# A change to a kernel

A Trainium2 kernel in raw Bass. Each change is traced through the code before it is run; then its result is given, and at the end why.

## The inputs

From the reference program:

~~~python
kernel_name = 'mk_adj_resnorm_d4_adj_r2_1ef789'
~~~

The reference program's inputs, by name, type and shape:

~~~text
x: float32 [4096, 128]
adj: float32 [4096, 4096]
L0_gnn_W1: float32 [128, 128]
L0_gnn_f1: float32 [4096]
L0_gnn_W2: float32 [128, 128]
L0_gnn_f2: float32 [4096]
L1_gnn_weight: float32 [256, 128]
L2_gnn_W_msg: float32 [128, 128]
L2_gnn_b_msg: float32 [128]
L2_gnn_W_q: float32 [128, 128]
L2_gnn_W_k: float32 [128, 128]
L2_gnn_gate_bias: float32 []
L2_gnn_W_upd: float32 [256, 128]
L2_gnn_b_upd: float32 [128]
L2_gnn_ln_gamma: float32 [128]
L2_gnn_ln_beta: float32 [128]
L3_gnn_W: float32 [128, 128]
L3_gnn_b: float32 [128]
~~~

## The kernel

This version passes the check below.

~~~python
from collections import namedtuple
from contextlib import ExitStack
import concourse.bass as bass
from concourse import mybir
P = 128
N = 4096
F = 128
NB = N // P
CH = 1024
NC = N // CH
CB = CH // P
SJ = 2
STEPS = NB // SJ
LOADS = 5
RING = 4
BANK = 512
HALVES = CH // BANK
HB = CB // HALVES
PASSES = 8
GATED = 6
AHEAD = 4
LONE_LOGITS = 5
A_EXP = 10
G_EXP = 12
Y_EXP = [3, -2, 0, -5, 5, 2, 5, 5]
Q_EXP, K_EXP = -3, 4
LN_EPS = 1e-5
RSQRT_GUESS = 0x5F3759DF
G_RING = 4
NEWTON = 3
ALU = mybir.AluOpType
ACT = mybir.ActivationFunctionType
AX = mybir.AxisListType.X
F32 = mybir.dt.float32
F16 = mybir.dt.float16
UP, DOWN = [0, 1, 2, 3], [3, 2, 1, 0]
ORDER = {0: UP, 1: UP, 2: DOWN, 3: UP, 4: DOWN, 5: UP, 6: UP, 7: UP, 8: DOWN}
WHOLE = (1, 7)
HALF = (2, 3, 4, 5, 8)
AHEAD_OF = (1, 2, 3, 4, 7)
LATE = (4,)
SAVED_IN = {(2, 0): 1, (3, 0): 1, (3, 1): 1, (2, 3): 2, (1, 3): 2, (0, 3): 2, (0, 2): 2, (1, 0): 3, (2, 1): 3,
            (3, 2): 3, (1, 2): 4, (0, 1): 4, (3, 3): 3, (2, 2): 3, (1, 1): 4, (0, 0): 4}
SQUARE_SLOTS = 4
GATED_ORDER = {0: [1, 2, 0, 3], 1: [0, 2, 3, 1], 2: [0, 1, 3, 2], 3: [0, 1, 2, 3]}
PER_CHUNK = {
    "rows": {0: 1, 1: 1, 2: 1, 3: 1, 4: 2, 5: 5, 6: 1, 7: 2, 8: 2},
    "x_T": {4: 1, 5: 1},
    "relu_z": {2: 1},
    "val": {1: 1, 3: 1, 4: 1, 5: 1, 6: 1},
    "nonlin": {6: 1, 7: 1, 8: 1},
    "swished": {7: 1, 8: 1},
    "resid": {6: 1, 8: 1},
    "ln": {4: 1, 5: 1, 6: 2, 8: 1},
    "msg": {5: 1},
    "qk": {5: 2},
}
def nth(stage, p, k, run=0):
    per = PER_CHUNK[stage]
    return NC * sum(n for q, n in per.items() if q < p) + per[p] * k + run + 1
OWN, BOTH, TAIL = "own", "own and next, step by step", "own, then next"
GROUP = STEPS // NC
Block = namedtuple("Block", "p k i j mode")
def blocks_of(p):
    o = ORDER[p]
    both, last = (BOTH, TAIL) if p in AHEAD_OF else (OWN, OWN)
    if p == GATED:
        at = [(k, j, OWN) for k in range(NC) for j in GATED_ORDER[k]]
    elif p in WHOLE:
        at = [(0, 0, OWN), (0, 1, OWN), (0, 2, OWN), (1, 1, OWN), (0, 3, OWN), (1, 2, OWN), (1, 3, OWN), (1, 0, both),
              (2, 2, OWN), (2, 3, OWN), (2, 0, both), (2, 1, both), (3, 3, OWN), (3, 0, both), (3, 1, both),
              (3, 2, last)]
    else:
        at = [(1, 1, OWN), (0, 0, OWN), (1, 0, OWN if p in LATE else last), (2, 2, OWN), (2, 0, both), (2, 1, both),
              (3, 3, OWN), (3, 0, both), (3, 1, both), (3, 2, last)]
        if p - 1 in LATE:
            at.insert(3, (2, 3, OWN))
    return [Block(p, k, o[k], o[j], mode) for k, j, mode in at]
Step = namedtuple("Step", "n p k i j0")
Unit = namedtuple("Unit", "step use s first last")
def plan():
    steps, units = [], []
    for p in range(1, PASSES + 1):
        for b in blocks_of(p):
            group = [Step(len(steps) + t, p, b.k, b.i, (b.j * GROUP + t) * SJ) for t in range(GROUP)]
            steps += group
            if p == GATED:
                units += [(st, "own", s) for st in group for s in range(SJ)]
            elif b.mode == BOTH:
                units += [(st, use, None) for st in group for use in ("own", "next")]
            else:
                units += [(st, "own", None) for st in group]
                if b.mode == TAIL:
                    units += [(st, "next", None) for st in group]
    key = [(st.p, st.k, use) for st, use, _ in units]
    first, last = {}, {}
    for n, x in enumerate(key):
        first.setdefault(x, n)
        last[x] = n
    return steps, [Unit(st, use, s, first[x] == n, last[x] == n) for n, ((st, use, s), x) in enumerate(zip(units, key))]
STREAM, UNITS = plan()
FIRST_USE, LAST_USE, SUM_DONE = {}, {}, {}
for _n, _u in enumerate(UNITS):
    FIRST_USE.setdefault(_u.step.n, _n)
    LAST_USE[_u.step.n] = _n
    SUM_DONE[_u.step.p, _u.step.k, _u.use] = _n
PLAIN_BEFORE = [sum(st.p != GATED for st in STREAM[:n]) for n in range(len(STREAM) + 1)]
GATED_FROM = PLAIN_BEFORE.index(PLAIN_BEFORE[-1] - sum(st.p > GATED for st in STREAM))
SQUARED = [st.n for st in STREAM if SAVED_IN.get((st.i, st.j0 * P // CH)) == st.p]
SQUARED_BEFORE = [sum(n < m for n in SQUARED) for m in range(len(STREAM) + 1)]
SAVED = sorted((p, k) for p, k, use in SUM_DONE if use == "next")
LAST_GATED = 10 + GATED
LENGTH = {0: 1, 1: 4, 2: 3, 3: 3, 4: 7, 5: 10, 6: 23, 7: 4, 8: 9, LAST_GATED: 14}
def timing(p, k):
    return LAST_GATED if (p, k) == (GATED, NC - 1) else p
def epilogues():
    out = [(0, k, k) for k in range(NC)]
    for p in range(1, PASSES + 1):
        for k in range(NC):
            q, kk, before = out[-1]
            out.append((p, k, max(SUM_DONE[p, k, "own"] + 1, before + LENGTH[timing(q, kk)])))
    return out[:-1]
EPILOGUES = epilogues()
def epilogue_by_unit():
    at = {}
    for p, k in SAVED:
        at.setdefault(SUM_DONE[p, k, "next"] + 1, []).append((p, k, "save"))
    for p, k, start in EPILOGUES:
        for t in range(LENGTH[timing(p, k)] + 1):
            at.setdefault(start + t, []).append((p, k, t))
    return at
DUE_AT = epilogue_by_unit()
THE_END = max(DUE_AT)
def build(nc, adj, x, xt, W1, f1, W2, f2, Wcat, W_msg, b_msg, W_qT, W_kT, gate_bias, W_upd, b_upd, ln_g,
          ln_b, W3, b3, out):
    with ExitStack() as ctx:
        def sb(name, shape, dt=F32):
            return ctx.enter_context(nc.sbuf_tensor(name, shape, dt))
        def sem(name):
            return ctx.enter_context(nc.semaphore(name))
        a_ring = sb("a_ring", [P, LOADS, SJ, CH])
        a_hi = sb("a_hi", [P, RING, SJ, CH], F16)
        a_lo = sb("a_lo", [P, RING, SJ, CH], F16)
        y_hi = sb("y_hi", [P, 2, N], F16)
        y_lo = sb("y_lo", [P, 2, N], F16)
        x_rows = sb("x_rows", [P, NB, F])
        x_T = sb("x_T", [P, N])
        squares = sb("squares", [P, SQUARE_SLOTS, SJ * CH])
        qT_hi, qT_lo, kT_hi, kT_lo = [squares[:, t, :].bitcast(F16) for t in range(SQUARE_SLOTS)]
        gates = sb("gates", [P, G_RING, CH])
        z_T = sb("z_T", [P, CH])
        val = sb("val", [P, CB, F])
        tmp = sb("tmp", [P, CB, F])
        tmp_T = tmp[:, :, :].rearrange("p b f -> p (b f)")
        xn = sb("xn", [P, CB, F])
        xn_T = xn[:, :, :].rearrange("p b f -> p (b f)")
        bn = sb("bn", [P, CB, 6])
        moments = sb("moments", [P, CB, 2])
        stats = sb("stats", [P, 3, CB])
        ident = sb("ident", [P, P])
        w1, w2, w3 = sb("w1", [P, F]), sb("w2", [P, F]), sb("w3", [P, F])
        wcat, wupd = sb("wcat", [P, 2, F]), sb("wupd", [P, 2, F])
        wmsg, w_qk = sb("wmsg", [P, F]), sb("w_qk", [P, F])
        wqT, wkT = tmp[:, 0, :], tmp[:, 1, :]
        f1c, f2c = sb("f1c", [P, NB]), sb("f2c", [P, NB])
        bmsg, gbias, b3c = sb("bmsg", [P, 1]), sb("gbias", [P, 1]), sb("b3c", [P, 1])
        bupd, gam, bet = sb("bupd", [P, F]), sb("gam", [P, F]), sb("bet", [P, F])
        acc = ctx.enter_context(nc.psum_tensor("acc", [P, 2, CH], F32))
        spare = ctx.enter_context(nc.psum_tensor("spare", [P, CH], F32))
        rows = ctx.enter_context(nc.psum_tensor("rows", [P, CB, F], F32))
        s_small = sem("small_loaded")
        s_w1, s_x = sem("w1_loaded"), sem("x_loaded")
        s_xt = [sem(f"xt_loaded{i}") for i in range(NC)]
        s_a = [sem(f"a_loaded{i}") for i in range(LOADS)]
        s_id0, s_id = sem("ident_zero"), sem("ident_ready")
        s_ahi, s_alo, s_unit = sem("a_hi_ready"), sem("a_lo_ready"), sem("unit_multiplied")
        s_lg, s_pr = sem("logits_ready"), sem("probs_ready")
        s_save = sem("squares_to_save")
        s_stored = [sem(f"squares_stored{i}") for i in range(SQUARE_SLOTS)]
        s_g, s_glo = sem("gates_ready"), sem("g_lo_ready")
        s_ghi = sem("g_hi_ready")
        s_rows, s_xT = sem("rows_written"), sem("x_T_saved")
        s_zt, s_val, s_nl, s_sw = sem("z_T_ready"), sem("val_ready"), sem("nonlinearity_done"), sem("swish_done")
        s_res = sem("residual_added")
        s_bn, s_moments, s_var = sem("ln_bn"), sem("ln_moments"), sem("ln_var")
        s_scaled, s_ln = sem("ln_gain_applied"), sem("ln_done")
        s_guess, s_newton = sem("ln_guess"), sem("ln_newton")
        s_yhi, s_y = sem("y_hi_ready"), sem("y_ready")
        s_saved, s_zrelu = sem("next_sums_saved"), sem("z_T_relu_done")
        s_wqk_product, s_wqk = sem("w_qk_product"), sem("w_qk_ready")
        s_msg, s_qkhi, s_qk = sem("m_T_ready"), sem("qk_hi_ready"), sem("qk_ready")
        s_half, s_out, s_last_out = sem("half_of_last_multiplied"), sem("out_stored"), sem("last_halves_stored")
        saved_squares = nc.dram_tensor("saved_squares", (NC, STEPS, P, SJ, CH), F32, kind="Internal").ap()
        small = [(w2[:], W2), (w3[:], W3), (wmsg[:], W_msg), (wqT, W_qT),
                 (wkT, W_kT), (wcat[:, :, :], Wcat.rearrange("(t k) n -> k t n", t=2)),
                 (wupd[:, :, :], W_upd.rearrange("(t k) n -> k t n", t=2)), (f1c[:], f1), (f2c[:], f2),
                 (bmsg[:], b_msg.rearrange("(k a) -> k a", a=1)), (gbias[:], gate_bias.partition_broadcast(P)),
                 (bupd[:], b_upd.partition_broadcast(P)), (gam[:], ln_g.partition_broadcast(P)),
                 (bet[:], ln_b.partition_broadcast(P)), (b3c[:], b3.rearrange("(k a) -> k a", a=1))]
        SMALL = 16 * len(small)
        def blk(t, b):
            return t[:, b * P:(b + 1) * P]
        def over_blocks(v):
            return v[:, :].unsqueeze(1).to_broadcast([P, CB, F])
        def over_features(v):
            return v.unsqueeze(2).to_broadcast([P, CB, F])
        def normalised(p, k, run=0):
            return xn[:, :, :] if p == GATED and run == 0 else x_chunk(p, k)
        def x_chunk(p, k):
            i = ORDER[p][k]
            return x_rows[:, i * CB:(i + 1) * CB, :]
        def x_T_chunk(p, k):
            i = ORDER[p][k]
            return x_T[:, i * CH:(i + 1) * CH]
        def y_chunk(y, p, k):
            i = ORDER[p][k]
            return y[:, p % 2, i * CH:(i + 1) * CH]
        def flat(v):
            return v.rearrange("p b f -> p (b f)")
        def y_ready(p, j):
            return NC * p + ORDER[p].index(j) + 1
        def epilogue(stages, since, until):
            for n in range(since, until + 1):
                for p, k, t in DUE_AT.get(n, []):
                    for stage in stages.get(timing(p, k), {}).get(t, []):
                        stage(p, k)
            return max(since, until + 1)
        def freed(st):
            return LAST_USE[st.n - RING] + 1 if st.n >= RING else 0
        def loaded(st):
            return a_ring[:, st.n % LOADS, :, :]
        def slot(t, st):
            return t[:, st.n % RING, :, :]
        def half(v, h):
            return v[:, h * HB:(h + 1) * HB, :]
        def half_T(v, h):
            return v[:, h * BANK:(h + 1) * BANK]
        def last(stage, n):
            return nth(stage, PASSES, NC - 1) - 1 + n
        def part(i):
            return gates[:, i, :]
        def gated_index(st, s):
            return (st.n - GATED_FROM) * SJ + s
        def square_slot(st):
            return SQUARED_BEFORE[st.n] % SQUARE_SLOTS
        def slot_free(u):
            before = STREAM[GATED_FROM + u // SJ - RING]
            return LAST_USE[before.n] + 1 - (SJ - 1 - u % SJ if before.p == GATED else 0)
        def in_idle_sums(u):
            return u % NB >= LONE_LOGITS and (u - LONE_LOGITS) % 2 == 0
        def logits_of(u):
            return acc[:, (u // NB + 1) % 2, :] if in_idle_sums(u) else spare[:, :]
        def logits_before(u):
            v = u - 1
            while v >= 0 and in_idle_sums(v) != in_idle_sums(u):
                v -= 1
            return v if in_idle_sums(u) is False or v // NB == u // NB else -1
        def takes_over(p, k):
            return (p - 1, NC - 1 - k) in SAVED
        def back(p):
            return 2.0 ** -((G_EXP if p == GATED else A_EXP) + Y_EXP[p - 1])
        def buffers_free(eng, p, k):
            if p == PASSES and k:
                eng.wait_ge(s_ln, nth("ln", p, k - 1))
            else:
                eng.wait_ge(s_y, NC * p + k)
            if p in (4, 5) and (p, k) != (4, 0):
                q, kk = (p, k - 1) if k else (p - 1, NC - 1)
                eng.wait_ge(s_xT, nth("x_T", q, kk))
        def y_source(p, k):
            if p in (0, 2, 5, 7):
                return flat(rows[:, :, :])
            return flat(val[:, :, :]) if p in (1, 3) else flat(normalised(p, k, 1))
        block = ctx.enter_context(nc.Block())
        @block.sync
        def _(sp):
            def load(st):
                if st.n >= LOADS:
                    before = STREAM[st.n - LOADS]
                    if before.p == GATED:
                        sp.wait_ge(s_g, gated_index(before, SJ - 1) + 1)
                    else:
                        sp.wait_ge(s_alo, PLAIN_BEFORE[before.n] + 1)
                        if before.n in SQUARED:
                            sp.wait_ge(s_save, SQUARED_BEFORE[before.n] + 1)
                source = adj
                if st.p == GATED:
                    source = saved_squares
                    if st.n == GATED_FROM:
                        for t in range(SQUARE_SLOTS):
                            sp.wait_ge(s_stored[t], 16 * len(SQUARED) // SQUARE_SLOTS)
                sp.dma_start(loaded(st), source[st.i, st.j0 // SJ]).then_inc(s_a[st.n % LOADS], 16)
                if st.n >= LOADS and before.n in SQUARED:
                    sp.dma_start(saved_squares[before.i, before.j0 // SJ],
                                 squares[:, square_slot(before), :].rearrange("p (s c) -> p s c", s=SJ)
                                 ).then_inc(s_stored[square_slot(before)], 16)
            for ic in range(NC):
                sp.dma_start(x_T[:, ic * CH:(ic + 1) * CH], xt[:, ic * CH:(ic + 1) * CH]).then_inc(s_xt[ic], 16)
                load(STREAM[ic])
            for st in STREAM[NC:]:
                load(st)
            for h in range(HALVES):
                sp.wait_ge(s_ln, last("ln", h + 1))
                first = ORDER[PASSES][NC - 1] * CB + h * HB
                sp.dma_start(out[:, first:first + HB, :], x_rows[:, first:first + HB, :]).then_inc(s_last_out, 16)
            sp.wait_ge(s_out, 16 * (NC - 1))
            sp.wait_ge(s_last_out, 16 * HALVES)
        @block.tensor
        def _(pe):
            def transposes(source):
                for b in range(CB):
                    last = pe.transpose(rows[:, b, :], source(b), ident[:, :])
                last.then_inc(s_rows, 1)
            def by_node(*terms):
                for b in range(CB):
                    for t, (left, right) in enumerate(terms):
                        last = pe.matmul(rows[:, b, :], blk(left, b), right, start=(t == 0), stop=(t == len(terms) - 1))
                last.then_inc(s_rows, 1)
            def by_feature(weight, right):
                for h in range(HALVES):
                    last = pe.matmul(flat(rows[:, :, :])[:, h * BANK:(h + 1) * BANK], weight,
                                     right[:, h * BANK:(h + 1) * BANK], start=True, stop=True)
                last.then_inc(s_rows, 1)
            def project(p, k):
                if p == 0:
                    pe.wait_ge(s_xt[k], 16)
                    if k:
                        pe.wait_ge(s_y, k)
                elif p == 2:
                    pe.wait_ge(s_zrelu, nth("relu_z", p, k))
                else:
                    pe.wait_ge(s_zt, NC * (p - 1) + k + 1)
                if p == 1 and k == 0:
                    pe.wait_ge(s_id, 1)
                    pe.wait_ge(s_small, SMALL)
                if p in (1, 3, 4):
                    transposes(lambda b: blk(z_T, b))
                elif p == 5:
                    by_node((x_T_chunk(p, k), wcat[:, 0, :]), (z_T, wcat[:, 1, :]))
                elif p == 6:
                    by_node((x_T_chunk(p, k), wupd[:, 0, :]), (z_T, wupd[:, 1, :]))
                elif p == 0:
                    by_node((x_T_chunk(p, k), w1[:, :]))
                elif p == 2:
                    by_node((z_T, w2[:, :]))
                else:
                    by_feature(w3[:], z_T)
            def swished_rows(p, k):
                pe.wait_ge(s_sw, nth("swished", p, k))
                transposes(lambda b: blk(xn_T, b))
            def x_transposes(p, k):
                pe.wait_ge(s_ln, nth("ln", p, k))
                transposes(lambda b: normalised(p, k)[:, b, :])
            def messages(p, k):
                pe.wait_ge(s_xT, nth("x_T", p, k))
                by_feature(wmsg[:], x_T_chunk(p, k))
            def query_key_weights(p, k):
                if k == 0:
                    pe.wait_ge(s_small, SMALL)
                    pe.matmul(spare[:, :F], wqT, wkT, start=True, stop=True).then_inc(s_wqk_product, 1)
            def queries(p, k):
                pe.wait_ge(s_msg, nth("msg", p, k))
                by_feature(w_qk[:], tmp_T)
            def message_rows(p, k):
                pe.wait_ge(s_qk, nth("qk", p, k, 1))
                transposes(lambda b: blk(tmp_T, b))
            stages = {
                0: {0: [project]},
                1: {2: [project, query_key_weights]},
                2: {2: [project]},
                3: {1: [project]},
                4: {1: [project], 7: [x_transposes]},
                5: {1: [project], 5: [x_transposes], 6: [messages], 7: [queries], 9: [message_rows]},
                6: {3: [project]},
                7: {1: [project], 3: [swished_rows]},
                8: {2: [project], 3: [swished_rows]},
                LAST_GATED: {1: [project]},
            }
            at = 0
            def blocks_in(unit):
                return range(SJ) if unit.s is None else [unit.s]
            def high_products(unit, halves=range(HALVES)):
                st = unit.step
                y_pass = st.p - 1 if unit.use == "own" else st.p
                sums = acc[:, st.k % 2, :] if unit.use == "own" else spare[:, :]
                for s in blocks_in(unit):
                    begins = unit.first and s == (unit.s or 0)
                    for y in (y_hi, y_lo):
                        for h in halves:
                            mm = pe.matmul(sums[:, h * BANK:(h + 1) * BANK], blk(y[:, y_pass % 2, :], st.j0 + s),
                                           slot(a_hi, st)[:, s, h * BANK:(h + 1) * BANK],
                                           start=(begins and y is y_hi), stop=False)
                return mm
            def low_products(unit, halves=range(HALVES)):
                st = unit.step
                y_pass = st.p - 1 if unit.use == "own" else st.p
                sums = acc[:, st.k % 2, :] if unit.use == "own" else spare[:, :]
                for s in blocks_in(unit):
                    for h in halves:
                        mm = pe.matmul(sums[:, h * BANK:(h + 1) * BANK], blk(y_hi[:, y_pass % 2, :], st.j0 + s),
                                       slot(a_lo, st)[:, s, h * BANK:(h + 1) * BANK],
                                       start=False, stop=(unit.last and s == SJ - 1))
                return mm
            def logit(u):
                st = STREAM[GATED_FROM + u // SJ]
                j = st.j0 + u % SJ
                before = logits_before(u)
                if before >= 0:
                    pe.wait_ge(s_pr, before + 1)
                if u % NB == LONE_LOGITS:
                    pe.wait_ge(s_zt, NC * (GATED - 1) + st.k)
                if j % CB == 0 and st.k == 0:
                    pe.wait_ge(s_qk, nth("qk", 5, ORDER[5].index(j // CB), 1 if u == 0 else 0))
                if u % NB == 0 and st.k:
                    pe.wait_ge(s_qk, nth("qk", 5, ORDER[5].index(st.i), 1))
                for t, (k, q) in enumerate([(kT_hi, qT_hi), (kT_hi, qT_lo), (kT_lo, qT_hi)]):
                    for h in range(HALVES):
                        mm = pe.matmul(logits_of(u)[:, h * BANK:(h + 1) * BANK], blk(k, j),
                                       q[:, st.i * CH + h * BANK:st.i * CH + (h + 1) * BANK],
                                       start=(t == 0), stop=(t == 2))
                mm.then_inc(s_lg, 1)
            pe.wait_ge(s_w1, 16)
            for n, unit in enumerate(UNITS[:-GROUP]):
                at = epilogue(stages, at, n)
                if 0 <= n - FIRST_USE[GATED_FROM] + AHEAD < NB * NC:
                    logit(n - FIRST_USE[GATED_FROM] + AHEAD)
                st = unit.step
                if st.p == GATED:
                    pe.wait_ge(s_ghi, gated_index(st, unit.s) + 1)
                elif FIRST_USE[st.n] == n:
                    pe.wait_ge(s_ahi, PLAIN_BEFORE[st.n] + 1)
                if unit.first and unit.use == "own" and (st.p, st.k) not in ((1, 0), (1, 1)):
                    pe.wait_ge(s_zt, NC * (st.p - 1) + st.k - 1)
                if unit.first and unit.use == "next" and not SAVED.index((st.p, st.k)):
                    pe.wait_ge(s_wqk, 1)
                if unit.first and unit.use == "next" and SAVED.index((st.p, st.k)):
                    pe.wait_ge(s_saved, SAVED.index((st.p, st.k)))
                if st.j0 % CB == 0 and not unit.s:
                    pe.wait_ge(s_y, y_ready(st.p - 1 if unit.use == "own" else st.p, st.j0 // CB))
                high_products(unit)
                if st.p == GATED:
                    pe.wait_ge(s_glo, gated_index(st, unit.s) + 1)
                elif FIRST_USE[st.n] == n:
                    pe.wait_ge(s_alo, PLAIN_BEFORE[st.n] + 1)
                low_products(unit).then_inc(s_unit, 1)
            epilogue(stages, at, THE_END)
            def half_step(t, h):
                unit = UNITS[t - GROUP]
                if h == 0:
                    pe.wait_ge(s_ahi, PLAIN_BEFORE[unit.step.n] + 1)
                high_products(unit, [h])
                if h == 0:
                    pe.wait_ge(s_alo, PLAIN_BEFORE[unit.step.n] + 1)
                return low_products(unit, [h])
            def project_half(h):
                pe.wait_ge(s_zt, NC * PASSES - 1 + h + 1)
                pe.matmul(half_T(flat(rows[:, :, :]), h), w3[:], half_T(z_T, h), start=True,
                          stop=True).then_inc(s_rows, 1)
            def swished_half(h):
                pe.wait_ge(s_sw, last("swished", h + 1))
                for b in range(h * HB, (h + 1) * HB):
                    mm = pe.transpose(rows[:, b, :], blk(xn_T, b), ident[:, :])
                mm.then_inc(s_rows, 1)
            for t, h in [(0, 0), (1, 0), (0, 1), (2, 0), (1, 1)]:
                half_step(t, h)
            half_step(3, 0).then_inc(s_half, 1)
            half_step(2, 1)
            project_half(0)
            half_step(3, 1).then_inc(s_half, 1)
            swished_half(0)
            project_half(1)
            swished_half(1)
        @block.scalar
        def _(act):
            act.dma_start(w1[:], W1).then_inc(s_w1, 16)
            def evacuate(p, k):
                if not takes_over(p, k):
                    act.wait_ge(s_unit, SUM_DONE[p, k, "own"] + 1)
                    buffers_free(act, p, k)
                    act.activation(z_T[:, :], acc[:, k % 2, :], ACT.Copy, scale=back(p)).then_inc(s_zt, 1)
            def save_sums(p, k):
                i = ORDER[p][k]
                act.wait_ge(s_unit, SUM_DONE[p, k, "next"] + 1)
                act.wait_ge(s_zt, NC * (p - 1) + k + 1)
                act.activation(part(i), spare[:, :], ACT.Copy, scale=back(p + 1)).then_inc(s_saved, 1)
            def relu_z(p, k):
                act.wait_ge(s_zt, NC * (p - 1) + k + 1)
                act.activation(z_T[:, :], z_T[:, :], ACT.Relu).then_inc(s_zrelu, 1)
            def y_high(p, k):
                if p in (0, 2, 5, 7):
                    act.wait_ge(s_rows, nth("rows", p, k, PER_CHUNK["rows"][p] - 1))
                elif p in (1, 3):
                    act.wait_ge(s_val, nth("val", p, k))
                else:
                    act.wait_ge(s_ln, nth("ln", p, k, PER_CHUNK["ln"][p] - 1))
                act.activation(y_chunk(y_hi, p, k), y_source(p, k), ACT.Copy, scale=2.0 ** Y_EXP[p]).then_inc(s_yhi, 1)
            def save_x_T(p, k):
                act.wait_ge(s_rows, nth("rows", p, k, 1))
                act.activation(x_T_chunk(p, k), flat(rows[:, :, :]), ACT.Copy).then_inc(s_xT, 1)
            def save_m_T(p, k):
                act.wait_ge(s_rows, nth("rows", p, k, 2))
                act.activation(tmp_T, flat(rows[:, :, :]), ACT.Identity, bias=bmsg[:, 0:1]).then_inc(s_msg, 1)
            def save_w_qk(p, k):
                if k == 0:
                    act.wait_ge(s_wqk_product, 1)
                    act.activation(w_qk[:], spare[:, :F], ACT.Copy).then_inc(s_wqk, 1)
            def qk_high(run, dst, exp):
                def go(p, k):
                    i = ORDER[p][k]
                    if k == 0 and not run:
                        for t in range(SQUARE_SLOTS):
                            act.wait_ge(s_stored[t], 16 * len(SQUARED) // SQUARE_SLOTS)
                    if run:
                        act.wait_ge(s_rows, nth("rows", p, k, 3))
                    else:
                        act.wait_ge(s_msg, nth("msg", p, k))
                    act.activation(dst[:, i * CH:(i + 1) * CH], flat(rows[:, :, :]) if run else tmp_T, ACT.Copy,
                                   scale=2.0 ** exp).then_inc(s_qkhi, 1)
                return go
            def relu(p, k):
                act.wait_ge(s_val, nth("val", p, k))
                act.activation(val[:, :, :], val[:, :, :], ACT.Relu).then_inc(s_nl, 1)
            def sigmoid(p, k):
                act.wait_ge(s_rows, nth("rows", p, k))
                act.activation(tmp_T, flat(rows[:, :, :]), ACT.Sigmoid, bias=b3c[:, 0:1]).then_inc(s_nl, 1)
            stages = {
                0: {0: [y_high]},
                1: {0: [evacuate], 1: [save_w_qk], 2: [y_high]},
                2: {0: [evacuate, relu_z], 2: [y_high]},
                3: {0: [evacuate], 2: [y_high]},
                4: {0: [evacuate], 5: [y_high], 7: [save_x_T]},
                5: {0: [evacuate], 5: [save_x_T], 6: [save_m_T], 7: [qk_high(0, kT_hi, K_EXP)],
                    8: [qk_high(1, qT_hi, Q_EXP)], 9: [y_high]},
                6: {1: [evacuate], 6: [relu], 23: [y_high]},
                7: {0: [evacuate], 2: [sigmoid], 3: [y_high]},
                8: {0: [evacuate], 2: [sigmoid]},
                LAST_GATED: {0: [evacuate], 3: [relu], 14: [y_high]},
            }
            for p in AHEAD_OF:
                stages[p]["save"] = [save_sums]
            at = 0
            def split_high(st):
                act.wait_ge(s_a[st.n % LOADS], 16 * (st.n // LOADS + 1))
                if st.n >= RING:
                    act.wait_ge(s_unit, freed(st))
                act.activation(slot(a_hi, st), loaded(st), ACT.Copy, scale=2.0 ** A_EXP).then_inc(s_ahi, 1)
                if st.n in SQUARED:
                    n = SQUARED_BEFORE[st.n]
                    if n >= SQUARE_SLOTS:
                        act.wait_ge(s_stored[square_slot(st)], 16 * (n // SQUARE_SLOTS))
                    act.activation(squares[:, square_slot(st), :].rearrange("p (s c) -> p s c", s=SJ), loaded(st),
                                   ACT.Square).then_inc(s_save, 1)
            def gate_high(u):
                st = STREAM[GATED_FROM + u // SJ]
                act.wait_ge(s_g, u + 1)
                act.wait_ge(s_unit, slot_free(u))
                act.activation(slot(a_hi, st)[:, u % SJ, :], gates[:, u % G_RING, :], ACT.Copy).then_inc(s_ghi, 1)
            for st in STREAM:
                if st.p != GATED:
                    at = epilogue(stages, at, freed(st))
                    split_high(st)
                    continue
                for s in range(SJ):
                    u = gated_index(st, s)
                    at = epilogue(stages, at, FIRST_USE[st.n] + s - AHEAD + 1)
                    act.wait_ge(s_lg, u + 1)
                    if u >= G_RING:
                        act.wait_ge(s_glo, u - G_RING + 1)
                    elif u == 0:
                        act.wait_ge(s_zt, NC * (GATED - 1) - 1)
                    act.activation(gates[:, u % G_RING, :], logits_of(u), ACT.Sigmoid, bias=gbias[:, 0:1],
                                   scale=2.0 ** -(Q_EXP + K_EXP) * F ** -0.5).then_inc(s_pr, 1)
                    if u >= 1:
                        gate_high(u - 1)
                    if u == NB * NC - 1:
                        gate_high(u)
            epilogue(stages, at, THE_END)
            for h in range(HALVES):
                act.wait_ge(s_half, h + 1)
                if h == 0:
                    buffers_free(act, PASSES, NC - 1)
                act.activation(half_T(z_T, h), half_T(acc[:, (NC - 1) % 2, :], h), ACT.Copy,
                               scale=back(PASSES)).then_inc(s_zt, 1)
                act.wait_ge(s_rows, last("rows", 1 if h == 0 else 3))
                act.activation(half_T(tmp_T, h), half_T(flat(rows[:, :, :]), h), ACT.Sigmoid,
                               bias=b3c[:, 0:1]).then_inc(s_nl, 1)
        @block.vector
        def _(dve):
            def take_over(p, k):
                if takes_over(p, k):
                    i = ORDER[p][k]
                    dve.wait_ge(s_unit, SUM_DONE[p, k, "own"] + 1)
                    buffers_free(dve, p, k)
                    dve.wait_ge(s_saved, SAVED.index((p - 1, ORDER[p - 1].index(i))) + 1)
                    dve.scalar_tensor_tensor(out=z_T[:, :], in0=acc[:, k % 2, :], scalar=back(p), in1=part(i),
                                             op0=ALU.mult, op1=ALU.add).then_inc(s_zt, 1)
            def y_low(p, k):
                dve.wait_ge(s_yhi, NC * p + k + 1)
                dve.scalar_tensor_tensor(out=y_chunk(y_lo, p, k), in0=y_source(p, k), scalar=2.0 ** Y_EXP[p],
                                         in1=y_chunk(y_hi, p, k), op0=ALU.mult, op1=ALU.subtract).then_inc(s_y, 1)
            def values(p, k):
                i = ORDER[p][k]
                dve.wait_ge(s_rows, nth("rows", p, k))
                if p == 1 and k == 0:
                    dve.wait_ge(s_small, SMALL)
                if p == 4 and k == 0:
                    dve.wait_ge(s_x, 16)
                if p in (1, 3):
                    right, op = over_features((f1c if p == 1 else f2c)[:, i * CB:(i + 1) * CB]), ALU.mult
                elif p in (4, 5):
                    right, op = x_chunk(p, k), ALU.add
                else:
                    right, op = over_blocks(bupd), ALU.add
                dve.tensor_tensor(val[:, :, :], rows[:, :, :], right, op).then_inc(s_val, 1)
            def swish(p, k):
                dve.wait_ge(s_nl, nth("nonlin", p, k))
                dve.scalar_tensor_tensor(out=xn_T, in0=flat(rows[:, :, :]), scalar=b3c[:, 0:1], in1=tmp_T, op0=ALU.add,
                                         op1=ALU.mult).then_inc(s_sw, 1)
            def residual(p, k):
                if p == GATED:
                    dve.wait_ge(s_ln, nth("ln", p, k, 0))
                else:
                    dve.wait_ge(s_rows, nth("rows", p, k, 1))
                update = xn if p == GATED else rows
                dve.tensor_tensor(val[:, :, :], update[:, :, :], x_chunk(p, k), ALU.add).then_inc(s_res, 1)
            def moments_of(blocks, before):
                for b in blocks:
                    dve.bn_stats(bn[:, b, :], val[:, b, :]).then_inc(s_bn, 1)
                dve.wait_ge(s_bn, before + len(blocks))
                for b in blocks:
                    dve.bn_aggr(moments[:, b, :], bn[:, b, :]).then_inc(s_moments, 1)
            def rstd_of(blocks, moments_done, n):
                var, r, t = [stats[:, v, blocks[0]:blocks[-1] + 1] for v in range(3)]
                as_int = lambda v: v.bitcast(mybir.dt.int32)
                dve.wait_ge(s_moments, moments_done)
                dve.tensor_scalar(var, moments[:, blocks[0]:blocks[-1] + 1, 1], LN_EPS, None,
                                  ALU.add).then_inc(s_var, 1)
                dve.wait_ge(s_var, n)
                dve.tensor_scalar(as_int(r), as_int(var), -0.5, float(RSQRT_GUESS), ALU.mult,
                                  ALU.add).then_inc(s_guess, 1)
                dve.wait_ge(s_guess, n)
                for step in range(NEWTON):
                    done = 3 * (NEWTON * (n - 1) + step)
                    if step:
                        dve.wait_ge(s_newton, done)
                    dve.tensor_tensor(t, r, r, ALU.mult).then_inc(s_newton, 1)
                    dve.wait_ge(s_newton, done + 1)
                    dve.scalar_tensor_tensor(out=t, in0=t, scalar=-0.5, in1=var, op0=ALU.mult,
                                             op1=ALU.mult).then_inc(s_newton, 1)
                    dve.wait_ge(s_newton, done + 2)
                    dve.scalar_tensor_tensor(out=r, in0=t, scalar=1.5, in1=r, op0=ALU.add,
                                             op1=ALU.mult).then_inc(s_newton, 1)
            def ln_moments(run, ready, stage):
                def go(p, k):
                    dve.wait_ge(ready, nth(stage, p, k))
                    moments_of(range(CB), CB * (nth("ln", p, k, run) - 1))
                return go
            def ln_rstd(run):
                def go(p, k):
                    n = nth("ln", p, k, run)
                    rstd_of(range(CB), CB * n, n)
                return go
            def normalise_blocks(blocks, dst, n):
                dve.wait_ge(s_newton, 3 * NEWTON * n)
                for b in blocks:
                    op = dve.tensor_scalar(dst(b), val[:, b, :], moments[:, b, 0:1], stats[:, 1, b:b + 1], ALU.subtract,
                                           ALU.mult)
                op.then_inc(s_ln, 1)
            def normalise(run):
                def go(p, k):
                    normalise_blocks(range(CB), lambda b: normalised(p, k, run)[:, b, :], nth("ln", p, k, run))
                return go
            def normalise_affine(p, k):
                n = nth("ln", p, k, 0)
                dve.wait_ge(s_newton, 3 * NEWTON * n)
                for b in range(CB):
                    dve.scalar_tensor_tensor(out=xn[:, b, :], in0=val[:, b, :], scalar=moments[:, b, 0:1], in1=gam[:, :],
                                             op0=ALU.subtract, op1=ALU.mult).then_inc(s_scaled, 1)
                for b in range(CB):
                    dve.wait_ge(s_scaled, CB * (nth("resid", p, k) - 1) + b + 1)
                    op = dve.scalar_tensor_tensor(out=xn[:, b, :], in0=xn[:, b, :], scalar=stats[:, 1, b:b + 1],
                                                  in1=bet[:, :], op0=ALU.mult, op1=ALU.add)
                op.then_inc(s_ln, 1)
            def qk_low(run, hi, lo, exp):
                def go(p, k):
                    i = ORDER[p][k]
                    dve.wait_ge(s_qkhi, nth("qk", p, k, run))
                    dve.scalar_tensor_tensor(out=lo[:, i * CH:(i + 1) * CH],
                                             in0=flat(rows[:, :, :]) if run else tmp_T, scalar=2.0 ** exp,
                                             in1=hi[:, i * CH:(i + 1) * CH], op0=ALU.mult,
                                             op1=ALU.subtract).then_inc(s_qk, 1)
                return go
            stages = {
                0: {0: [y_low]},
                1: {0: [take_over], 1: [values], 2: [y_low]},
                2: {0: [take_over], 2: [y_low]},
                3: {0: [take_over], 1: [values], 2: [y_low]},
                4: {0: [take_over], 1: [values, ln_moments(0, s_val, "val"), ln_rstd(0), normalise(0)], 5: [y_low]},
                5: {0: [take_over], 1: [values], 2: [ln_moments(0, s_val, "val"), ln_rstd(0), normalise(0)],
                    7: [qk_low(0, kT_hi, kT_lo, K_EXP)], 8: [qk_low(1, qT_hi, qT_lo, Q_EXP)], 9: [y_low]},
                6: {5: [values], 8: [ln_moments(0, s_nl, "nonlin")], 10: [ln_rstd(0)], 12: [normalise_affine],
                    15: [residual], 17: [ln_moments(1, s_res, "resid")], 20: [ln_rstd(1)], 21: [normalise(1)],
                    23: [y_low]},
                7: {2: [swish], 3: [y_low]},
                8: {0: [take_over], 2: [swish], 4: [residual], 5: [ln_moments(0, s_res, "resid")], 6: [ln_rstd(0), normalise(0)]},
                LAST_GATED: {2: [values], 4: [ln_moments(0, s_nl, "nonlin")], 5: [ln_rstd(0)], 6: [normalise_affine],
                    8: [residual], 10: [ln_moments(1, s_res, "resid")], 11: [ln_rstd(1), normalise(1)], 14: [y_low]},
            }
            at = 0
            def split_low(st):
                dve.wait_ge(s_ahi, PLAIN_BEFORE[st.n] + 1)
                dve.scalar_tensor_tensor(out=slot(a_lo, st).rearrange("p s c -> p (s c)"),
                                         in0=loaded(st).rearrange("p s c -> p (s c)"), scalar=2.0 ** A_EXP,
                                         in1=slot(a_hi, st).rearrange("p s c -> p (s c)"), op0=ALU.mult,
                                         op1=ALU.subtract).then_inc(s_alo, 1)
            def gate_low(u):
                st = STREAM[GATED_FROM + u // SJ]
                dve.wait_ge(s_ghi, u + 1)
                dve.tensor_tensor(slot(a_lo, st)[:, u % SJ, :], gates[:, u % G_RING, :], slot(a_hi, st)[:, u % SJ, :],
                                  ALU.subtract).then_inc(s_glo, 1)
            for st in STREAM:
                if st.p != GATED:
                    at = epilogue(stages, at, freed(st))
                    split_low(st)
                    continue
                for s in range(SJ):
                    u = gated_index(st, s)
                    at = epilogue(stages, at, FIRST_USE[st.n] + s - AHEAD + 1)
                    dve.wait_ge(s_pr, u + 1)
                    dve.wait_ge(s_a[st.n % LOADS], 16 * (st.n // LOADS + 1))
                    dve.scalar_tensor_tensor(out=gates[:, u % G_RING, :], in0=gates[:, u % G_RING, :],
                                             scalar=2.0 ** G_EXP, in1=loaded(st)[:, s, :], op0=ALU.mult,
                                             op1=ALU.mult).then_inc(s_g, 1)
                    if u >= 1:
                        gate_low(u - 1)
                    if u == NB * NC - 1:
                        gate_low(u)
            epilogue(stages, at, THE_END)
            def swish_half(h):
                dve.wait_ge(s_nl, last("nonlin", h + 1))
                dve.scalar_tensor_tensor(out=half_T(xn_T, h), in0=half_T(flat(rows[:, :, :]), h), scalar=b3c[:, 0:1],
                                         in1=half_T(tmp_T, h), op0=ALU.add, op1=ALU.mult).then_inc(s_sw, 1)
            def moments_half(h):
                dve.wait_ge(s_rows, last("rows", 2 if h == 0 else 4))
                dve.tensor_tensor(half(val, h), half(rows, h), half(x_chunk(PASSES, NC - 1), h),
                                  ALU.add).then_inc(s_res, 1)
                dve.wait_ge(s_res, last("resid", h + 1))
                moments_of(range(h * HB, (h + 1) * HB), CB * last("ln", 0) + h * HB)
            def rstd_half(h):
                rstd_of(range(h * HB, (h + 1) * HB), CB * last("ln", 0) + (h + 1) * HB, last("ln", h + 1))
            def normalise_half(h):
                first = ORDER[PASSES][NC - 1] * CB
                normalise_blocks(range(h * HB, (h + 1) * HB), lambda b: x_rows[:, first + b, :], last("ln", h + 1))
            swish_half(0)
            moments_half(0)
            swish_half(1)
            rstd_half(0)
            normalise_half(0)
            moments_half(1)
            rstd_half(1)
            normalise_half(1)
        @block.gpsimd
        def _(pool):
            pool.memset(ident[:, :], 0.0).then_inc(s_id0, 1)
            pool.wait_ge(s_id0, 1)
            pool.affine_select(out=ident[:, :], in_=ident[:, :], compare_op=ALU.not_equal, fill=1.0, base=0,
                               pattern=[[-1, P]], channel_multiplier=1).then_inc(s_id, 1)
            def store(p, k):
                i = ORDER[p][k]
                pool.wait_ge(s_ln, nth("ln", p, k))
                pool.dma_start(out[:, i * CB:(i + 1) * CB, :], x_chunk(p, k)).then_inc(s_out, 16)
            stages = {8: {6: [store]}}
            at = 0
            pool.wait_ge(s_alo, RING)
            for dst, src in small:
                pool.dma_start(dst, src).then_inc(s_small, 16)
            pool.wait_ge(s_alo, STEPS * NC)
            pool.dma_start(x_rows[:, :, :], x).then_inc(s_x, 16)
            epilogue(stages, at, THE_END)
def kernel(**inputs):
    import numpy as np
    import concourse.bacc as bacc
    from concourse.bass_utils import run_bass_kernel_spmd
    def columns(v):
        return np.ascontiguousarray(v.reshape(NB, P).T)
    adj = np.asarray(inputs["adj"])
    x = np.asarray(inputs["x"])
    laid_out = {
        "adj": np.ascontiguousarray(adj.reshape(NC, CH, STEPS, SJ, P).transpose(0, 2, 4, 3, 1)),
        "x": np.ascontiguousarray(x.reshape(NB, P, F).transpose(1, 0, 2)),
        "xt": np.ascontiguousarray(x.T),
        "W1": np.asarray(inputs["L0_gnn_W1"]), "f1": columns(np.asarray(inputs["L0_gnn_f1"])),
        "W2": np.asarray(inputs["L0_gnn_W2"]), "f2": columns(np.asarray(inputs["L0_gnn_f2"])),
        "Wcat": np.asarray(inputs["L1_gnn_weight"]),
        "W_msg": np.asarray(inputs["L2_gnn_W_msg"]), "b_msg": np.asarray(inputs["L2_gnn_b_msg"]),
        "W_qT": np.ascontiguousarray(np.asarray(inputs["L2_gnn_W_q"]).T),
        "W_kT": np.ascontiguousarray(np.asarray(inputs["L2_gnn_W_k"]).T),
        "gate_bias": np.asarray(inputs["L2_gnn_gate_bias"]).reshape(1),
        "W_upd": np.asarray(inputs["L2_gnn_W_upd"]), "b_upd": np.asarray(inputs["L2_gnn_b_upd"]),
        "ln_g": np.asarray(inputs["L2_gnn_ln_gamma"]), "ln_b": np.asarray(inputs["L2_gnn_ln_beta"]),
        "W3": np.asarray(inputs["L3_gnn_W"]), "b3": np.asarray(inputs["L3_gnn_b"]),
    }
    nc = bacc.Bacc("TRN2", target_bir_lowering=False, num_devices=1)
    arrays, args = {}, {}
    for name, a in laid_out.items():
        arrays[f"{name}_dram"] = a
        args[name] = nc.dram_tensor(f"{name}_dram", a.shape, mybir.dt.from_np(a.dtype), kind="ExternalInput").ap()
    args["out"] = nc.dram_tensor("out_dram", (P, NB, F), F32, kind="ExternalOutput").ap()
    build(nc, **args)
    r = run_bass_kernel_spmd(nc, [arrays], core_ids=[0])
    return np.ascontiguousarray(r.results[0]["out_dram"].transpose(1, 0, 2)).reshape(N, F)
~~~

## The check

Each version is built for the chip and then run in the instruction-level simulator with its race detector on. The run must end, and the outputs must be finite and agree with the reference within bounds. A version can fail by a data race, a semaphore race, a deadlock, NaN or inf, wrong values, a read of memory that it has not written, or a refusal by the build. The simulator fills memory that was never written with NaN and refuses most reads of bytes that still belong to an earlier tile.

## Change 1, to the kernel above

~~~diff
--- before.py
+++ after.py
@@ -174,6 +174,7 @@
         s_a = [sem(f"a_loaded{i}") for i in range(LOADS)]
         s_id0, s_id = sem("ident_zero"), sem("ident_ready")
         s_ahi, s_alo, s_unit = sem("a_hi_ready"), sem("a_lo_ready"), sem("unit_multiplied")
+        s_hi_used = sem("high_half_multiplied")
         s_lg, s_pr = sem("logits_ready"), sem("probs_ready")
         s_save = sem("squares_to_save")
         s_stored = [sem(f"squares_stored{i}") for i in range(SQUARE_SLOTS)]
@@ -267,6 +268,11 @@
             if p in (4, 5) and (p, k) != (4, 0):
                 q, kk = (p, k - 1) if k else (p - 1, NC - 1)
                 eng.wait_ge(s_xT, nth("x_T", q, kk))
+        def low_half_made(eng, n, s):
+            if STREAM[n].p == GATED:
+                eng.wait_ge(s_glo, gated_index(STREAM[n], s) + 1)
+            else:
+                eng.wait_ge(s_alo, PLAIN_BEFORE[n] + 1)
         def y_source(p, k):
             if p in (0, 2, 5, 7):
                 return flat(rows[:, :, :])
@@ -437,7 +443,7 @@
                     pe.wait_ge(s_saved, SAVED.index((st.p, st.k)))
                 if st.j0 % CB == 0 and not unit.s:
                     pe.wait_ge(s_y, y_ready(st.p - 1 if unit.use == "own" else st.p, st.j0 // CB))
-                high_products(unit)
+                high_products(unit).then_inc(s_hi_used, 1)
                 if st.p == GATED:
                     pe.wait_ge(s_glo, gated_index(st, unit.s) + 1)
                 elif FIRST_USE[st.n] == n:
@@ -542,7 +548,8 @@
             def split_high(st):
                 act.wait_ge(s_a[st.n % LOADS], 16 * (st.n // LOADS + 1))
                 if st.n >= RING:
-                    act.wait_ge(s_unit, freed(st))
+                    act.wait_ge(s_hi_used, freed(st))
+                    low_half_made(act, st.n - RING, SJ - 1)
                 act.activation(slot(a_hi, st), loaded(st), ACT.Copy, scale=2.0 ** A_EXP).then_inc(s_ahi, 1)
                 if st.n in SQUARED:
                     n = SQUARED_BEFORE[st.n]
@@ -553,7 +560,8 @@
             def gate_high(u):
                 st = STREAM[GATED_FROM + u // SJ]
                 act.wait_ge(s_g, u + 1)
-                act.wait_ge(s_unit, slot_free(u))
+                act.wait_ge(s_hi_used, slot_free(u))
+                low_half_made(act, st.n - RING, u % SJ)
                 act.activation(slot(a_hi, st)[:, u % SJ, :], gates[:, u % G_RING, :], ACT.Copy).then_inc(s_ghi, 1)
             for st in STREAM:
                 if st.p != GATED:
@@ -709,6 +717,8 @@
             at = 0
             def split_low(st):
                 dve.wait_ge(s_ahi, PLAIN_BEFORE[st.n] + 1)
+                if st.n >= RING:
+                    dve.wait_ge(s_unit, freed(st))
                 dve.scalar_tensor_tensor(out=slot(a_lo, st).rearrange("p s c -> p (s c)"),
                                          in0=loaded(st).rearrange("p s c -> p (s c)"), scalar=2.0 ** A_EXP,
                                          in1=slot(a_hi, st).rearrange("p s c -> p (s c)"), op0=ALU.mult,
@@ -716,6 +726,7 @@
             def gate_low(u):
                 st = STREAM[GATED_FROM + u // SJ]
                 dve.wait_ge(s_ghi, u + 1)
+                dve.wait_ge(s_unit, slot_free(u))
                 dve.tensor_tensor(slot(a_lo, st)[:, u % SJ, :], gates[:, u % G_RING, :], slot(a_hi, st)[:, u % SJ, :],
                                   ALU.subtract).then_inc(s_glo, 1)
             for st in STREAM:
~~~

### Trace

1. Hunks in order.
 - New semaphore `s_hi_used`.
 - New helper `low_half_made(eng, n, s)`, waiting on `s_glo` (gated step) or `s_alo` (plain step).
 - PE main loop: `high_products(unit).then_inc(s_hi_used, 1)`.
 - ACT `split_high`: the `s_unit` wait at `freed(st)` becomes `s_hi_used` at `freed(st)`, plus `low_half_made(act, st.n - RING, SJ - 1)`; it guards `a_hi`.
 - ACT `gate_high`: the same swap at `slot_free(u)`, with half `u % SJ`.
 - DVE `split_low`: new wait `s_unit >= freed(st)` if `st.n >= RING`; it guards `a_lo`.
 - DVE `gate_low`: new wait `s_unit >= slot_free(u)`.
 No buffer, shape or bank changes.

2. Constants: NB=32, STEPS=16, GROUP=4, RING=4, SJ=2. Only one semaphore is added to a few dozen; the Trainium skill's page on the architecture gives 256 per NeuronCore. `low_half_made` uses `gated_index`, which `build` defines further down, but the helper is called only inside the engine blocks, after both definitions. `STREAM`, `PLAIN_BEFORE` and `GATED` are module names. No name is missing.

3. Readers of `a_hi`. `high_products` reads `slot(a_hi, st)` as the moving operand for `y_hi` and `y_lo`; `low_products` reads `slot(a_lo, st)` with `y_hi` and never touches `a_hi`. On DVE, `split_low` and `gate_low` read the slot of `a_hi` as `in1`. So there are two reader groups: PE high matmuls and one DVE subtraction. Question: does the new ACT guard cover both? `s_hi_used` covers the first and `low_half_made` the second.

4. Does one increment on the last matmul of `high_products` stand for all of them? The returned `mm` is the last over s, y and h. The Trainium skill's page on TensorE states that matmuls start and complete in program order, so that increment implies the earlier ones, including both 512-column halves and both s.

5. Counting `s_hi_used`. It rises once per unit in `UNITS[:-GROUP]`, so after unit n it reads n+1, the same index as `s_unit`. `freed(st)` is `LAST_USE[st.n - 4] + 1`. First trip: step 4 reuses slot 0; step 0 has one OWN unit 0, so the wait is for 1, met once unit 0's high matmuls finish. Middle, a BOTH group in pass 1: a step has "own" then "next" units, LAST_USE is the "next" one, and its high products are the last read. For TAIL, the next units follow the four own units and LAST_USE names them.
 Last trip: the final four units increment neither `s_hi_used` nor `s_unit`. Pass 8's last block is OWN (8 is not in `AHEAD_OF`), so those units are the last four steps. The last `split_high`, for step L-1, waits on LAST_USE[L-5]+1, which is len(UNITS)-4: exactly the final value reached. No wait is out of reach.

6. Gated indexing. Units in pass 6 are (step, s). `slot_free(u)` for a gated predecessor is LAST_USE+1-(1-u%2): for s=0 the count after the s=0 unit, for s=1 the count after s=1. `low_half_made(act, st.n-4, u%2)` waits `s_glo >= gated_index(before, u%2)+1`, which is `gate_low` of that same half. For the first four gated steps the predecessor is plain (pass 5): the wait is `s_alo >= PLAIN_BEFORE[n]+1`, the whole slot. For the first four steps of pass 7 the predecessor is gated and half SJ-1=1 is waited for; `gate_low` increments in u order, so both halves are done. All transitions match.

7. Writers of `a_lo`. Formerly `s_ahi` (for gated halves `s_ghi`) carried the PE release to DVE; now it carries only the high part. Is `a_lo` overwritten while unit LAST_USE[st-4]'s low matmuls still read it? `split_low` waits `s_unit >= freed(st)` and `gate_low` waits `s_unit >= slot_free(u)`, both before the write. `s_unit` is raised by the last low matmul. The wait closes it, in each direction across the gated border too, since both helpers look four steps back.

8. Other accesses that might have leaned on ACT's or DVE's old `s_unit` wait.
 - `acc`: PE restarts it on `s_zt`; `evacuate` and `take_over` wait `s_unit` at SUM_DONE themselves.
 - `spare`: `save_sums` waits `s_unit` itself and PE waits `s_saved`; logits wait `s_pr`.
 - `y_hi`/`y_lo` of pass p overwrite pass p-2's, whose readers on PE are pass p-1 own units and pass p-2 next units. `y_high` follows `s_rows` (or `s_val`, `s_ln`), which follows `s_zt`, which follows SUM_DONE of pass p; the low products reading `y_hi` are therefore complete.
 - `a_ring`: `load` waits `s_alo` or `s_g`, plus `s_save` for squared steps; `s_alo` implies `s_ahi` for the same step, so both readers are done.
 - `gates`: the sigmoid waits `s_glo >= u-3`, and `gate_low` follows `s_ghi`; u=0 waits `s_zt`. `save_sums` in pass 7 waits a unit count after all gated low products.
 - `squares`: `s_stored`, unchanged.
 None of these rested on the removed wait.

9. Deadlock. ACT's new conditions: high matmuls of an earlier unit (earlier than its `s_unit`) and the earlier step's `s_alo`/`s_glo`, which that unit's low matmuls already needed. Both are implied by the old wait. DVE's new waits were implied before through `s_ahi`/`s_ghi`. Issue order is unchanged on all engines, so any circular wait here would have existed in the old graph. For example, `gate_high(u-1)` comes after sigmoid u and needs `s_glo` from eight half-blocks back, long issued on DVE. No cycle.

10. Semaphore discipline. `s_hi_used` is raised by PE only, `s_alo` and `s_glo` by DVE only, each instruction carrying one increment and none being cleared. A value can be met only by one ordered increment. The final `half_step` calls use the returned `mm` for `s_half` only; high products there carry no increment and nobody waits for them.

11. Weighing. Arithmetic and written bytes are unchanged, so values, NaN and refusals have no source. The riskiest new access is ACT overwriting a slot of `a_hi` while low products still run and DVE may still subtract; `low_half_made(act, st.n - RING, SJ - 1)` closes the latter, and the separate `a_lo` buffer with DVE's `s_unit` wait closes the rest. The forecast is that the version passes.

Verdict before the run: it passes the check (chance of passing: 94 in 100).

### Result

The version passed the check. It also gave the right result on a Trainium2 chip.

## Why change 1 passed

A near version failed with a data race:

~~~text
RaceCondition: Single-core race (core 0)
WRITE(a_hi) without proper synchronization with prior op READ(a_hi) which is DVE instruction #9, but this WRITE is only synchronized with DVE instructions through #8.
Prior Instruction I-11824 : DVE TensorScalarPtr wait:S[unit_multiplied]>=2 out=[dt.float16@a_lo_set+2048:[[8192, 128], [1, 2048]]] in=[dt.float32@a_ring_set:[[10240, 128], [1, 2048]], 1024, dt.float16@a_hi_set+2048:[[8192, 128], [1, 2048]]] op0=AluOpType.mult reverse0=False op1=AluOpType.subtract reverse1=False apply_transpose=False is_tensor_scalar_addr=False is_scalar_tensor_tensor=True is_tensor_tensor_scan=False negate_second_output=False  update:S[a_lo_ready]++1
[cut]
~~~

From that version to this one:

~~~diff
--- before.py
+++ after.py
@@ -269,4 +269,9 @@
                 q, kk = (p, k - 1) if k else (p - 1, NC - 1)
                 eng.wait_ge(s_xT, nth("x_T", q, kk))
+        def low_half_made(eng, n, s):
+            if STREAM[n].p == GATED:
+                eng.wait_ge(s_glo, gated_index(STREAM[n], s) + 1)
+            else:
+                eng.wait_ge(s_alo, PLAIN_BEFORE[n] + 1)
         def y_source(p, k):
             if p in (0, 2, 5, 7):
@@ -545,4 +550,5 @@
                 if st.n >= RING:
                     act.wait_ge(s_hi_used, freed(st))
+                    low_half_made(act, st.n - RING, SJ - 1)
                 act.activation(slot(a_hi, st), loaded(st), ACT.Copy, scale=2.0 ** A_EXP).then_inc(s_ahi, 1)
                 if st.n in SQUARED:
@@ -556,4 +562,5 @@
                 act.wait_ge(s_g, u + 1)
                 act.wait_ge(s_hi_used, slot_free(u))
+                low_half_made(act, st.n - RING, u % SJ)
                 act.activation(slot(a_hi, st)[:, u % SJ, :], gates[:, u % G_RING, :], ACT.Copy).then_inc(s_ghi, 1)
             for st in STREAM:
~~~

The place most easily broken is ACT's overwrite of an `a_hi` slot. That slot has two readers: PE's `high_products`, and DVE's subtraction, which takes `slot(a_hi, st)` as `in1` in `split_low` and `gate_low`. The old wait on `s_unit` covered both, because PE raises it after `low_products`, which follow PE's wait on `s_alo` or `s_glo`. For a step with one unit, and for each gated half, `s_hi_used` is raised before that wait, so it covers PE's reads alone.

`low_half_made(act, st.n - RING, SJ - 1)` and, in `gate_high`, `low_half_made(act, st.n - RING, u % SJ)` restore the DVE edge.

The near version lacks exactly these lines and the helper they call. Its message names a WRITE of `a_hi` against a DVE read: instruction #9, which reads `a_hi_set+2048` and updates `a_lo_ready`, while the write is ordered with DVE only through #8. The instruction is a `split_low`, waiting `unit_multiplied>=2`; the writer is not printed, and is likely the `split_high` four steps later. The rule, from the code and the message: a write must be ordered after every reader of the slot.

The `a_lo` slot, released earlier through `s_ahi` or, for gated halves, `s_ghi`, is kept by the new `s_unit` waits in `split_low` and `gate_low`; a version without those was not run.

The trace in hindsight. The forecast was right. Step 3 decided it by naming two reader groups of `a_hi`, and steps 6 and 7 closed the slot indexing and the `a_lo` release.

Step 2 is false in "which `build` defines further down": `gated_index` is defined above `buffers_free`, and `low_half_made` is inserted below it. The name is bound either way, so the conclusion stands.

Step 9's "eight half-blocks back" holds: `gate_high(u-1)` waits on `s_glo` for the step `RING` = 4 earlier in the same half, and a gated step has two halves, so that is u-9, eight before u-1.

Step 5's last wait recounts: LAST_USE[L-5]+1 = len(UNITS)-4, the final value of `s_hi_used`. The simulator pass settles the doubts on races and deadlock there; the chip run gave the right result.

To carry over. When a buffer's release moves to an earlier semaphore, list every engine that reads the buffer and check that the new waits cover each one, as the old later semaphore may have covered a second reader through another wait.
